# A change to a kernel

A Trainium2 kernel in raw Bass. Each change is traced through the code before it is run; then its result is given, and at the end why.

## The inputs

From the reference program:

~~~python
kernel_name = 'mk_conv_preact_d4_conv_nchw16_29c659'
~~~

The reference program's inputs, by name, type and shape:

~~~text
x: float32 [1, 16, 2048, 2048]
L0_conv_weights: float32 [15, 16, 16]
L0_conv_bias: float32 [15]
L1_conv_weights: float32 [15, 16, 16]
L1_conv_bias: float32 [15]
L2_conv_weights: float32 [15, 16, 16]
L2_conv_bias: float32 [15]
L3_conv_weights: float32 [15, 16, 16]
L3_conv_bias: float32 [15]
~~~

## The kernel

This version passes the check below. Parts that the changes do not touch are left out, as marked.

~~~python
from collections import namedtuple
from contextlib import ExitStack
import numpy as np
import concourse.bass as bass
from concourse import mybir
LAYERS = 4
CH = 16
BLK = 128
SUB = 8
GRP = BLK // SUB
CG = GRP // 4
GW = BLK + GRP
LOOK = 3
SLOTS = 4
ROWS = 6 * CH
FEATS = 5 * CH
EPS = 1e-5
U_, V_, E_, B_, P_, Q_ = (slice(CH * k, CH * k + CH) for k in range(6))
(D_DIA, D_GAM, D_TRACE, D_RHO, D_TOTAL, R_DIA, SWAP, R_GAM, SAME, S_DIA, S_GAM, ALL_TRACE, R_RHO, S_RHO,
 ALL_TOTAL) = range(15)
Step = namedtuple("Step", "t i j k kind tail slot par off group prev")
Step.__doc__ = """One mirrored pair of blocks (i, j) and (j, i).
t: its number; kind: 'diag' (i == j) or 'off'; k: (j - i) mod blocks; tail: the last steps, k = blocks / 2;
slot, par: load buffer and parity; off: off-diagonal steps before it; group: number of its column block j in order of use."""
def main_step(j, k, nb, prev=None):
    spj = nb // 2
    return Step(j * spj + k, (j + nb - k) % nb, j, k, "off" if k else "diag", False, k % SLOTS, k % 2,
                j * (spj - 1) + max(k - 1, 0), j, prev)
def tail_step(q, nb, prev=None):
    spj = nb // 2
    return Step(nb * spj + q, q + spj, q, spj, "off", True, q % SLOTS, q % 2, nb * (spj - 1) + q, nb + q, prev)
def walk(eng, nb, step):
    spj = nb // 2
    step(main_step(0, 0, nb))
    def column(j):
        for k in range(1, spj):
            step(main_step(j, k, nb, main_step(j, k - 1, nb)))
    column(0)
    step(main_step(1, 0, nb, main_step(0, spj - 1, nb)))
    with eng.Fori(1, nb - 1) as j:
        column(j)
        step(main_step(j + 1, 0, nb, main_step(j, spj - 1, nb)))
    column(nb - 1)
    for q in range(spj):
        step(tail_step(q, nb, tail_step(q - 1, nb) if q else main_step(nb - 1, spj - 1, nb)))
def ahead(s, nb):
    spj = nb // 2
    if s.tail:
        return tail_step(s.j + LOOK, nb) if s.j + LOOK < spj else None
    if s.k + LOOK < spj:
        return main_step(s.j, s.k + LOOK, nb)
    if isinstance(s.j, int) and s.j == nb - 1:
        return tail_step(s.k + LOOK - spj, nb)
    return main_step(s.j + 1, s.k + LOOK - spj, nb)
def constants(n):
    eye = np.eye
    ca = np.arange(BLK)
    sub = (ca[:, None] % SUB == np.arange(SUB)).astype(np.float32)
    chan = (ca[:, None] // SUB == np.arange(CH)).astype(np.float32)
# ... lines 60 to 64 left out
    part = np.arange(BLK)
    def gram_place(first):
        m = np.zeros((BLK, FEATS))
        m[:, first:first + CH] = chan / (4. * n * n)
        return m
    def channel_spread(first):
        m = np.zeros((FEATS, BLK))
        m[first:first + CH] = chan.T / 2
        return m
    pieces = {
        "ident": eye(BLK),
        "sub": sub,
        "half_chan": chan / 2,
        "mean": np.full((BLK, BLK), 1. / n),
        "gram_s": gram_place(3 * CH),
        "gram_t": gram_place(4 * CH),
        "feat_scale": np.broadcast_to(np.where(f < 3 * CH, 1. / n, -2. / n), (BLK, FEATS)),
        "blocks": ((f[:, None] // CH == f // CH) & (f >= 3 * CH)) | ((f[:, None] < 3 * CH) & (f < 3 * CH)),
        "energy": same_group * energy[r // CH],
# ... lines 84 to 102 left out
    pick_channel = np.tile(np.repeat(eye(CH), SUB, axis=1), (3, 1))
    pick_group = np.tile(np.repeat(eye(GRP), BLK, axis=1), (3, 1))
    return blob, where, pick_channel, pick_group
def build(nc, x, weights, biases, const_f32, const_channel, const_group, out, where):
    F32, BF16 = mybir.dt.float32, mybir.dt.bfloat16
    ALU, ACT, AX = mybir.AluOpType, mybir.ActivationFunctionType, mybir.AxisListType
    n = x.shape[2]
    nb = n // BLK
    spj = nb // 2
# ... lines 112 to 114 left out
    ds = bass.ds
# ... lines 116 to 120 left out
    with ctx:
        def sb(name, shape, dt=F32):
            return ctx.enter_context(nc.sbuf_tensor(name, shape, dt))
        def sem(name):
            return ctx.enter_context(nc.semaphore(name))
        TILE = CH * BLK
        xt = sb("xt", [BLK, SLOTS, TILE])
        yt = sb("yt", [BLK, SLOTS, TILE])
        st0 = sb("st0", [BLK, 2, GRP, GW])
        late = sb("late", [BLK, 6 * TILE])
        const = sb("const", [BLK, const_f32.shape[1]])
        both_slots = sb("both_slots", [BLK, max(2 * steps * CH, 2 * n)])
        row_slots = both_slots[:, 0:steps * CH]
        col_slots = both_slots[:, steps * CH:2 * steps * CH]
        shared = sb("shared", [BLK, 2, 4 * BLK])
        jsum, t_sb = shared[:, :, 0:nb * GRP], shared
        gram = sb("gram", [BLK, 2, BLK])
        dia = sb("dia", [BLK, nb, CH])
        lowrank = sb("lowrank", [112, 2, n], BF16)
        colterm = sb("colterm", [48, 2, n], BF16)
        moving = sb("moving", [112, 2 * 2 * GRP * BLK], BF16)
        wt = sb("wt", [CH, LAYERS, 15, CH])
        bias_sb = sb("bias_sb", [1, LAYERS, 15])
        beta = sb("beta", [1, LAYERS])
        brow = sb("brow", [1, LAYERS, ROWS])
        step_m = sb("step_m", [97, LAYERS, ROWS])
# ... lines 147 to 163 left out
        ones = sb("ones", [1, 256])
        st1 = late[:, 0:2 * GRP * GW].rearrange("p (s g w) -> p s g w", s=2, g=GRP)
        f1 = late[:, 0:nb * FEATS].rearrange("p (i f) -> p i f", f=FEATS)
        f1s = late[:, nb * FEATS:2 * nb * FEATS].rearrange("p (i f) -> p i f", f=FEATS)
        parts = late[0:112, 0:n].bitcast(BF16).rearrange("p (s n) -> p s n", s=2)
        at_b = 2 * GRP * GW
        wsize = LAYERS * 6 * ROWS
        place = [late[0:CH, at_b + m * wsize:at_b + (m + 1) * wsize].rearrange("p (l r o) -> p l r o", l=LAYERS, r=6)
                 for m in range(2)]
        spread = late[:, at_b:at_b + 2 * nb * GRP * SUB].rearrange("p (s v a) -> p s v a", s=2, a=SUB)
        terms = both_slots[0:112, 0:2 * n].rearrange("p (s n) -> p s n", s=2)
        at_c = at_b + 2 * wsize
        coef_d = late[0:FEATS, 3 * TILE:3 * TILE + SUB * BLK].rearrange("f (k c a) -> f k c a", k=SUB, c=CH)
        dterm = late[:, 5 * TILE:5 * TILE + n].rearrange("p (v a) -> p v a", a=SUB)
        masked = late[:, at_c:at_c + TILE]
        f2 = late[0:FEATS, 0:3 * n].rearrange("f (i a r g) -> f i a r g", a=SUB, r=3, g=GRP)
        wtmp = late[0:CH, at_c + TILE:at_c + TILE + 4 * LAYERS * CH].rearrange("p (k l o) -> p k l o", k=4, l=LAYERS)
        at_i = at_c + TILE + 4 * LAYERS * CH
        row_i, col_i = (late[:, at_i + m * nb * CH:at_i + (m + 1) * nb * CH].rearrange("p (i c) -> p i c", c=CH)
                        for m in range(2))
        gtmp = late[:, at_c:at_c + 2 * BLK].rearrange("p (k w) -> p k w", k=2)
        junk = [(shared[:, ch // 4, 256 + 64 * (ch % 4):320 + 64 * (ch % 4)] if ch < 8
                 else late[:, at_i + 64 * (ch - 8):at_i + 64 * (ch - 7)]).bitcast(BF16) for ch in range(CH)]
        st = [st0, st1]
        out_ij = [late[:, b * TILE:(b + 1) * TILE].rearrange("p (g b) -> p g b", g=GRP) for b in range(2)]
        out_ji = [late[:, (2 + b) * TILE:(3 + b) * TILE].rearrange("p (c a) -> p c a", c=CH) for b in range(2)]
        out_jit = late[:, 4 * TILE:5 * TILE].rearrange("p (q w) -> p q w", q=4)
        ps = ctx.enter_context(nc.psum_tensor("ps", [BLK, 8, 512], F32))
        def c(name):
            rows, at, width = where[name]
            return const[0:rows, at:at + width]
        ident, sub = c("ident"), c("sub")
        x_in = [sem(f"x_in{s}") for s in range(SLOTS)]
        y_in = [sem(f"y_in{s}") for s in range(SLOTS)]
        const_in, weights_in, lowrank_in = sem("const_in"), sem("weights_in"), sem("lowrank_in")
        onehot_set, zeroed = sem("onehot_set"), sem("zeroed")
        place_done, matrices_in, beta_done = sem("place_done"), sem("matrices_in"), sem("beta_done")
        yt_ready, yt_used, st_ready = sem("yt_ready"), sem("yt_used"), sem("st_ready")
        gram_step, gram_used = sem("gram_step"), sem("gram_used")
        rows_done, dia_masked, dia_done = sem("rows_done"), sem("dia_masked"), sem("dia_done")
        pool_own, dve_own = sem("pool_own"), sem("dve_own")
        rows_folded = sem("rows_folded")
        to_pe, from_pe = sem("to_pe"), sem("from_pe")
        f2_ready, f2_done, root_in, root_out = sem("f2_ready"), sem("f2_done"), sem("root_in"), sem("root_out")
        terms_ready = sem("terms_ready")
        terms_b, terms_a = sem("terms_b"), sem("terms_a")
        colterm_done, middle_done = sem("colterm_done"), sem("middle_done")
# ... lines 211 to 215 left out
        ji_stored = [sem(f"ji_stored{b}") for b in range(2)]
        def wait(eng, s, value):
            if not (isinstance(value, int) and value <= 0):
                eng.wait_ge(s, value)
        pass1_loads = steps // SLOTS
        def slot_turn(s):
            return s.t // SLOTS if isinstance(s.t, int) else s.j * (spj // SLOTS) + s.k // SLOTS
        def par_turn(s):
            return s.t // 2 if isinstance(s.t, int) else s.j * (spj // 2) + s.k // 2
        def ji_before(s):
            if s.tail:
                return nb * (spj // 2 - 1 + s.par) + s.j // 2
            return s.j * (spj // 2 - 1 + s.par) + (s.k - 1) // 2
        def gram_index(s):
            return nb * 2 + s.j if s.tail else 2 * s.j + (s.kind == "off")
        moved_sums = [row_slots[:, k * nb * GRP:(k + 1) * nb * GRP] for k in range(2)]
        block = ctx.enter_context(nc.Block())
        @block.sync
        def _(sp):
            sp.dma_start(const[:, :], const_f32).then_inc(const_in, 16)
            def held(v):
                if not isinstance(v, int):
                    sp.compute_val(v)
                return v
            def load1(s):
                sp.dma_start(yt[:, s.slot].rearrange("p (c b) -> p c b", c=CH),
                             x_rows[s.j, :, :, s.i, :]).then_inc(y_in[s.slot], 16)
                sp.dma_start(xt[:, s.slot].rearrange("p (c b) -> p c b", c=CH),
                             x_rows[s.i, :, :, s.j, :]).then_inc(x_in[s.slot], 16)
            def load2(s):
                sp.dma_start(yt[:, s.slot].rearrange("p (c b) -> p c b", c=CH),
                             x_rows[s.j, :, :, s.i, :]).then_inc(y_in[s.slot], 16)
                for a in range(SUB):
                    sp.dma_start(xt[a:BLK:SUB, s.slot].rearrange("p (g b) -> p g b", g=GRP),
                                 x_chan[:, s.i, a, :, s.j, :]).then_inc(x_in[s.slot], 16)
            first = [main_step(0, k, nb) for k in range(LOOK)]
            for s in first:
                load1(s)
            for layer in range(LAYERS):
                sp.dma_start(wt[:, layer], weights[layer].rearrange("k c o -> c k o")).then_inc(weights_in, 16)
                sp.dma_start(bias_sb[:, layer], biases[layer].rearrange("(z k) -> z k", z=1)).then_inc(weights_in, 16)
            sp.wait_ge(zeroed, 1)
            for p in range(2):
                for i in range(nb):
                    sp.dma_start(lowrank[0:48, p, i * BLK:(i + 1) * BLK], const_channel).then_inc(lowrank_in, 16)
                for q in range(2):
                    sp.dma_start(moving[64:112, (2 * p + q) * TILE:(2 * p + q + 1) * TILE],
                                 const_group).then_inc(lowrank_in, 16)
            def pass1(s):
                nxt = ahead(s, nb)
                if nxt:
                    nxt = nxt._replace(i=held(nxt.i), j=held(nxt.j))
                t, turned = held(s.t), held(2 * s.t)
                masked_count = held(s.prev.j + 1) if s.prev and s.prev.kind == "diag" else 0
                wait(sp, dia_masked, masked_count)
                wait(sp, st_ready, t)
                wait(sp, rows_done, t)
                wait(sp, yt_ready, turned)
                if nxt:
                    load1(nxt)
                else:
                    load2(first[s.t + LOOK - steps])
            walk(sp, nb, pass1)
            sp.wait_ge(place_done, 1)
            for m, dst in enumerate((step_m, step_mean)):
                for rb in range(6):
                    sp.dma_start(dst[rb * CH:(rb + 1) * CH], place[m][:, :, rb, :]).then_inc(matrices_in, 16)
            sp.wait_ge(beta_done, 1)
            sp.dma_start(step_mean[96:97], brow[:, :, :]).then_inc(matrices_in, 16)
            def store_ji(s):
                if s.kind == "off":
                    i, j = held(s.i), held(s.j)
                    wait(sp, ji_copied, held(4 * s.off + 4))
                    sp.dma_start(out_rows[j, :, :, i, :], out_ji[s.par]).then_inc(ji_stored[s.par], 16)
            def pass2(s):
                nxt = ahead(s, nb)
                if not s.prev:
                    sp.wait_ge(st_ready, steps)
                    sp.wait_ge(rows_done, steps)
                    sp.wait_ge(yt_ready, 2 * steps)
                if nxt:
                    nxt = nxt._replace(i=held(nxt.i), j=held(nxt.j))
                    wait(sp, yt2_used, held(4 * s.t))
                    load2(nxt)
                if s.prev:
                    store_ji(s.prev)
            walk(sp, nb, pass2)
            store_ji(tail_step(spj - 1, nb))
            for b in range(2):
                sp.wait_ge(ij_stored[b], 16 * SUB * steps // 2)
                sp.wait_ge(ji_stored[b], 16 * (nb * (spj // 2 - 1 + b) + spj // 2))
        @block.gpsimd
        def _(pool):
            own = [0]
            def link(ins):
                own[0] += 1
                ins.then_inc(pool_own, 1)
                pool.wait_ge(pool_own, own[0])
            pool.wait_ge(const_in, 16)
            for b in range(2):
                for k in range(2):
                    last = nc.gpsimd.tensor_copy(st[b][:, k, :, BLK:GW],
                                                 c("onehot").rearrange("p (g w) -> p g w", g=GRP))
            last.then_inc(onehot_set, 1)
            nc.gpsimd.memset(lowrank[:, :, :], 0.0)
            nc.gpsimd.memset(moving[:, :], 0.0).then_inc(zeroed, 1)
            def masked_diagonal(s):
                pool.wait_ge(x_in[s.slot], 16 * (slot_turn(s) + 1))
                wait(pool, dia_done, s.j)
                nc.gpsimd.tensor_tensor(masked.rearrange("p (c b) -> p c b", c=CH),
                                        xt[:, s.slot].rearrange("p (c b) -> p c b", c=CH),
                                        ident.unsqueeze(1).to_broadcast([BLK, CH, BLK]),
                                        ALU.mult).then_inc(dia_masked, 1)
            masked_diagonal(main_step(0, 0, nb))
            pool.wait_ge(weights_in, 16 * 2 * LAYERS)
            coefs, mean_coefs = place
            def w(k):
                return wt[:, :, k, :]
            def put(dst, a, b, op=ALU.add):
                link(nc.gpsimd.tensor_tensor(dst, a, b, op))
            def neg(dst, a):
                link(nc.gpsimd.tensor_scalar(dst, a, -1.0, None, ALU.mult))
            link(nc.gpsimd.memset(coefs, 0.0))
            link(nc.gpsimd.memset(mean_coefs, 0.0))
            UR, VR, ER, BR, PR, QR = range(6)
# ... lines 341 to 368 left out
            mb = mean_coefs
            def more(rb, cols, a, op=ALU.add):
                put(mb[:, :, rb, cols], mb[:, :, rb, cols], a, op)
            for rb, r, s_ in ((UR, R_RHO, S_RHO), (VR, R_GAM, S_GAM), (ER, R_DIA, S_DIA)):
# ... lines 373 to 385 left out
            link(nc.gpsimd.tensor_scalar(td, w(D_TOTAL), 1.0 / n, None, ALU.mult))
            more(ER, E_, td)
            own[0] += 1
            nc.gpsimd.tensor_tensor(mb[:, :, BR, E_], mb[:, :, BR, E_], td, ALU.subtract).then_inc(pool_own, 1)
            pool.wait_ge(pool_own, own[0])
            nc.gpsimd.memset(col[:, 7:8], 0.0).then_inc(place_done, 1)
            with pool.Fori(1, nb) as j:
                masked_diagonal(main_step(j, 0, nb))
            pool.wait_ge(rows_done, steps)
            slots = row_slots[:, 0:nb * spj * CH].rearrange("p (j k c) -> p j k c", j=nb, k=spj)
            tail = row_slots[:, nb * spj * CH:].rearrange("p (j c) -> p j c", c=CH)
            link(nc.gpsimd.tensor_copy(row_i, slots[:, :, 0]))
            for k in range(1, spj):
                nc.gpsimd.tensor_tensor(row_i[:, 0:nb - k], row_i[:, 0:nb - k], slots[:, k:nb, k], ALU.add)
                link(nc.gpsimd.tensor_tensor(row_i[:, nb - k:nb], row_i[:, nb - k:nb], slots[:, 0:k, k], ALU.add))
            nc.gpsimd.tensor_tensor(row_i[:, spj:nb], row_i[:, spj:nb], tail, ALU.add).then_inc(rows_folded, 1)
            pool.wait_ge(from_pe, 1)
            link(nc.gpsimd.memset(terms, 0.0))
            nc.gpsimd.memset(col[:, 6:7], 0.0).then_inc(terms_ready, 1)
            def store_ij(s):
                pool.wait_ge(out_done, 4 * s.t + 4)
                for a in range(SUB):
                    pool.dma_start(out_chan[:, s.i, a, :, s.j, :],
                                   out_ij[s.par][a:BLK:SUB]).then_inc(ij_stored[s.par], 16)
            walk(pool, nb, store_ij)
        @block.scalar
        def _(act):
            def row_sums(s):
                act.wait_ge(x_in[s.slot], 16 * (slot_turn(s) + 1))
                wait(act, rows_done, s.t)
                for ch in range(CH):
                    last = nc.scalar.activation(junk[ch], xt[:, s.slot, ch * BLK:(ch + 1) * BLK], ACT.Copy,
                                                accum_out=row_slots[:, ds(s.t * CH + ch, 1)])
                last.then_inc(rows_done, 1)
            walk(act, nb, row_sums)
            act.wait_ge(f2_ready, 1)
            for b in range(n // 512):
                for r in range(3):
                    last = nc.scalar.activation(f2[:, 4 * b:4 * b + 4, :, r].rearrange("f i a g -> f (i a) g"),
                                                ps[0:FEATS, 4 + b].rearrange("f (v g) -> f v g", g=GRP), ACT.Copy)
            last.then_inc(f2_done, 1)
            for layer in range(LAYERS):
                act.wait_ge(root_in, layer + 1)
                nc.scalar.activation(col[:, 4:5], col[:, 3:4], ACT.Sqrt).then_inc(root_out, 1)
            act.wait_ge(terms_ready, 1)
            for b in range(nb // 2):
                act.wait_ge(terms_b, b + 1)
                last = nc.scalar.activation(terms[0:48, :, b * 256:(b + 1) * 256],
                                            ps[0:48, b].rearrange("p (s n) -> p s n", s=2), ACT.Copy)
                last.then_inc(terms_a, 1)
            def column_terms(m, j):
                base = (m % 2) * (2 * TILE)
                for k in range(2):
                    last = nc.scalar.activation(
                        moving[0:48, ds(base + k * TILE, TILE)].rearrange("p (g b) -> p g b", g=GRP),
                        colterm[:, k, ds(j * BLK, BLK)].unsqueeze(1).to_broadcast([48, GRP, BLK]), ACT.Copy)
                last.then_inc(moving_ready, 1)
            def more_terms(s):
                if s.tail and 0 < s.j < spj - 1:
                    act.wait_ge(mix_ready, 4 * s.t)
                    column_terms(nb + s.j + 1, s.j + 1)
                elif s.tail and s.j == 0:
                    act.wait_ge(mix_ready, 4 * s.t)
                    column_terms(nb + 1, 1)
                elif s.k == 1 and not (isinstance(s.j, int) and s.j == 0):
                    act.wait_ge(mix_ready, 4 * spj * s.j)
                    if isinstance(s.j, int):
                        column_terms(nb, 0)
                    else:
                        column_terms(s.j + 1, s.j + 1)
            def copy_t(s, q):
                idx = 4 * s.t + q
                act.wait_ge(tmix_ready, idx + 1)
                wait(act, out_done, idx - 1)
                nc.scalar.activation(t_sb[:, q % 2], ps[:, 4 + q % 2], ACT.Copy).then_inc(t_copied, 1)
            def copy_ji(s, q):
                if s.kind == "diag":
                    return
                act.wait_ge(jit_turned, 4 * s.off + q + 1)
                wait(act, ji_stored[s.par], 16 * ji_before(s))
                nc.scalar.activation(
                    out_ji[s.par].rearrange("p c (a g) -> p g c a", g=GRP)[:, CG * q:CG * q + CG],
                    ps[:, 6 + q % 2].rearrange("p (g c a) -> p g c a", g=CG, c=CH), ACT.Copy).then_inc(ji_copied, 1)
            def pass2(s):
                for q in range(4):
                    if q or s.prev:
                        copy_t(s if q else s.prev, (q - 1) % 4)
                    if q == 3 or s.prev:
                        copy_ji(s if q == 3 else s.prev, (q - 3) % 4)
                    if q == 0:
                        more_terms(s)
# ... lines 477 to 487 left out
        def _(dve):
            own = [0]
            def link(ins):
                own[0] += 1
                ins.then_inc(dve_own, 1)
                dve.wait_ge(dve_own, own[0])
# ... lines 494 to 496 left out
            def form(s):
                dve.wait_ge(x_in[s.slot], 16 * (slot_turn(s) + 1))
                wait(dve, gram_step, s.t - 1)
                for h in range(2):
                    dve.wait_ge(yt_ready, 2 * s.t + h + 1)
# ... lines 502 to 508 left out
                    nc.vector.tensor_reduce(col_slots[:, ds(s.t * CH + 8 * h, 8)],
                                            ps[:, 2 * h:2 * h + 2].rearrange("p k (c b) -> p (k c) b", c=4),
                                            AX.X, ALU.add).then_inc(yt_used, 1)
            def take_gram(s):
                g = gram_index(s)
                dve.wait_ge(gram_step, s.t + 1)
                wait(dve, gram_used, g)
                bank = 4 + 2 * (s.par if s.tail else (s.kind == "off"))
                last = nc.vector.scalar_tensor_tensor(gram[:, :, :], ps[:, bank:bank + 2, 0:BLK],
                                                      1.0 if s.kind == "diag" else 2.0, gram[:, :, :],
                                                      ALU.mult, ALU.add)
                if s.kind == "off":
                    part = ps[:, bank:bank + 2, BLK:GW]
                    dst = jsum[:, :, ds(s.j * GRP, GRP)]
                    last = tt(dst, part, dst, ALU.add) if s.tail else nc.vector.tensor_copy(dst, part)
                last.then_inc(gram_used, 1)
            def ends_group(s):
                return s.kind == "diag" or s.tail or s.k == spj - 1
            def pass1(s):
                form(s)
                if s.prev and ends_group(s.prev):
                    take_gram(s.prev)
                if s.k == 2 and not s.tail:
                    dve.wait_ge(dia_masked, s.j + 1)
                    nc.vector.tensor_reduce(dia[:, ds(s.j, 1), :].rearrange("p i c -> p (i c)"),
                                            masked.rearrange("p (c b) -> p c b", c=CH),
                                            AX.X, ALU.add).then_inc(dia_done, 1)
            walk(dve, nb, pass1)
            dve.wait_ge(yt_used, 2 * steps)
            dve.wait_ge(rows_done, steps)
            slots = col_slots[:, 0:nb * spj * CH].rearrange("p (j k c) -> p j k c", j=nb, k=spj)
            tail = col_slots[:, nb * spj * CH:].rearrange("p (j c) -> p j c", c=CH)
            link(nc.vector.tensor_copy(col_i, slots[:, :, 0]))
            for k in range(1, spj):
                tt(col_i[:, 0:nb - k], col_i[:, 0:nb - k], slots[:, k:nb, k], ALU.add)
                link(tt(col_i[:, nb - k:nb], col_i[:, nb - k:nb], slots[:, 0:k, k], ALU.add))
            link(tt(col_i[:, spj:nb], col_i[:, spj:nb], tail, ALU.add))
# ... lines 546 to 548 left out
            nc.vector.tensor_copy(brow[:, :, 0:4 * CH],
                                  beta[:, :].unsqueeze(2).to_broadcast([1, LAYERS, 4 * CH])).then_inc(beta_done, 1)
            take_gram(tail_step(spj - 1, nb))
            dve.wait_ge(gram_used, groups)
            link(nc.vector.memset(rs[:, :, :], 0.0))
            link(nc.vector.memset(normed[:, :], 0.0))
            nc.vector.memset(normed[96:97, FEATS:FEATS + 1], 1.0)
            nc.vector.memset(ones[:, :], 1.0)
            nc.vector.memset(m80[:, :, :], 0.0)
            link(nc.vector.memset(mean_row[:, :], 0.0))
            dve.wait_ge(matrices_in, 16 * 13)
            dve.wait_ge(rows_folded, 1)
            width = nb * GRP
            for k, op in enumerate((ALU.subtract, ALU.add)):
                v = moved_sums[k]
                link(tt(v, jsum[:, 0], jsum[:, 1], op))
                last = tt(spread[:, k], v.unsqueeze(2).to_broadcast([BLK, width, SUB]),
                          sub.unsqueeze(1).to_broadcast([BLK, width, SUB]), ALU.mult)
            last.then_inc(to_pe, 1)
            for k in range(2):
                g3 = gtmp[:, k].rearrange("p (c a) -> p c a", c=CH)
                link(tt(g3, gram[:, k].rearrange("p (c a) -> p c a", c=CH),
                        sub.unsqueeze(1).to_broadcast([BLK, CH, SUB]), ALU.mult))
                link(nc.vector.tensor_reduce(rs[:, k, (3 + k) * CH:(4 + k) * CH], g3, AX.X, ALU.add))
            dve.wait_ge(from_pe, 1)
            for k, own_side in enumerate((row_i, col_i)):
                link(tt(f1[:, :, k * CH:(k + 1) * CH], own_side[:, :, :],
                        ps[:, k, 0:nb * CH].rearrange("p (i c) -> p i c", c=CH), ALU.add))
            link(nc.vector.tensor_scalar(f1[:, :, 0:2 * CH], f1[:, :, 0:2 * CH], 1.0 / n, None, ALU.mult))
            dve.wait_ge(dia_done, nb)
            nc.vector.tensor_copy(f1[:, :, 2 * CH:3 * CH], dia[:, :, :]).then_inc(to_pe, 1)
            dve.wait_ge(to_pe, 2)
            dve.wait_ge(from_pe, 2)
            link(nc.vector.tensor_copy(means[:, :], ps[:, 2, 0:3 * CH]))
# ... lines 583 to 592 left out
            tt(f1s, f1, c("feat_scale").unsqueeze(1).to_broadcast([BLK, nb, FEATS]),
               ALU.mult).then_inc(to_pe, 1)
            link(nc.vector.tensor_copy(state[:, 0:FEATS], c("state")))
            link(nc.vector.tensor_copy(state_t[:, :], c("state_t")))
            dve.wait_ge(from_pe, 3)
            link(nc.vector.tensor_copy(state[:, FEATS:], ps[0:ROWS, 0, 0:1]))
            link(nc.vector.tensor_copy(m_col[:, :], ps[0:FEATS, 0, 1:2]))
            tt(phi[:, :], ps[0:FEATS, 3, 0:FEATS], c("blocks"), ALU.mult).then_inc(to_pe, 1)
            pe_in, pe_out = 4, 3
            for layer in range(LAYERS):
# ... lines 603 to 605 left out
                link(tt(prod[:, :], state[:, 0:FEATS], ps[0:ROWS, 1, 0:FEATS], ALU.mult))
                nc.vector.tensor_reduce(col[:, 2:3], prod[:, :], AX.X, ALU.add).then_inc(to_pe, 1)
                dve.wait_ge(from_pe, pe_out + 2)
                nc.vector.tensor_scalar(col[:, 3:4], ps[0:ROWS, 2, 0:1], EPS, None, ALU.add).then_inc(root_in, 1)
                dve.wait_ge(root_out, layer + 1)
                link(nc.vector.reciprocal(col[:, 5:6], col[:, 4:5]))
# ... lines 612 to 639 left out
            for k in range(2):
                last = tt(kron[:, k], ps[:, k, 0:CH].unsqueeze(2).to_broadcast([BLK, CH, SUB]),
                          sub.unsqueeze(1).to_broadcast([BLK, CH, SUB]), ALU.mult)
            last.then_inc(to_pe, 1)
            dve.wait_ge(from_pe, pe_out + 2)
            tt(dterm, ps[:, 3, 0:width].unsqueeze(2).to_broadcast([BLK, width, SUB]),
               sub.unsqueeze(1).to_broadcast([BLK, width, SUB]), ALU.mult).then_inc(to_pe, 1)
            dve.wait_ge(terms_ready, 1)
            for b in range(nb // 2):
# ... lines 649 to 651 left out
            link(last)
            dve.wait_ge(terms_a, nb // 2)
            for keep in ("keep_mid", "keep_low"):
                link(nc.vector.tensor_copy(parts, terms))
                link(nc.vector.scalar_tensor_tensor(terms, parts, c(keep)[0:112], terms, ALU.mult, ALU.add))
            dve.wait_ge(lowrank_in, 16 * (2 * nb + 4))
            nc.vector.tensor_copy(colterm[:, :, :], terms[0:48]).then_inc(colterm_done, 1)
            nc.vector.tensor_copy(lowrank[64:112], terms[64:112]).then_inc(middle_done, 1)
            dve.wait_ge(middle_done, 1)
            dve.wait_ge(colterm_done, 1)
            def form2(s, q):
                idx = 4 * s.t + q
                if q == 0:
                    dve.wait_ge(x_in[s.slot], 16 * (pass1_loads + SUB * (slot_turn(s) + 1)))
                dve.wait_ge(yt2_ready, idx + 1)
                wait(dve, mix_ready, idx - 3)
                for k, op in enumerate((ALU.add, ALU.subtract)):
                    last = tt(st0[:, k, CG * q:CG * q + CG, 0:BLK],
                              xt[:, s.slot, q * 512:(q + 1) * 512].rearrange("p (g b) -> p g b", g=CG),
                              ps[:, q % 2].rearrange("p (g b) -> p g b", g=CG), op)
                last.then_inc(yt2_used, 1)
            def combine(s, q):
# ... lines 674 to 676 left out
                if q == 0:
                    wait(dve, ij_stored[s.par], 16 * SUB * par_turn(s))
                s_prod = ps[:, 2 + q % 2].rearrange("p (g b) -> p g b", g=CG)
                t_prod = t_sb[:, q % 2].rearrange("p (g b) -> p g b", g=CG)
                dst = out_ij[s.par][:, CG * q:CG * q + CG]
                first = tt(dst, s_prod, t_prod, ALU.add)
                if s.kind == "diag":
                    first.then_inc(diag_own, 1)
                    if q == 3:
                        wait(dve, jit_turned, 4 * s.off)
                    dve.wait_ge(diag_own, 4 * s.j + q + 1)
                    flat = late[:, s.par * TILE + CG * q * BLK:s.par * TILE + CG * (q + 1) * BLK]
# ... lines 689 to 698 left out
            def pass2(s):
                for q in range(4):
                    form2(s, q)
                    if q >= 2 or s.prev:
                        combine(s if q >= 2 else s.prev, (q - 2) % 4)
# ... lines 704 to 707 left out
        def _(pe):
            mm = nc.tensor.matmul
            pe.wait_ge(const_in, 16)
            def turn(s):
                pe.wait_ge(y_in[s.slot], 16 * (slot_turn(s) + 1))
                for h in range(2):
                    wait(pe, yt_used, 2 * s.t + h - 1)
                    for ch in range(8 * h, 8 * h + 8):
                        last = nc.tensor.transpose(ps[:, ch // 4, (ch % 4) * BLK:(ch % 4 + 1) * BLK],
                                                   yt[:, s.slot, ch * BLK:(ch + 1) * BLK], ident)
                    last.then_inc(yt_ready, 1)
            def grams(s):
                g = gram_index(s)
                opens = s.kind == "diag" or s.tail or s.k == 1
                closes = s.kind == "diag" or s.tail or s.k == spj - 1
                bank = 4 + 2 * (s.par if s.tail else (s.kind == "off"))
                pe.wait_ge(st_ready, s.t + 1)
                if opens and s.kind == "off":
                    pe.wait_ge(gram_used, g - 1)
                width = BLK if s.kind == "diag" else GW
                for k in range(2):
                    for grp in range(GRP):
                        last = mm(ps[:, bank + k, 0:width], st[s.par][:, k, grp, 0:BLK], st[s.par][:, k, grp, 0:width],
                                  start=opens and grp == 0, stop=closes and grp == GRP - 1)
                last.then_inc(gram_step, 1)
            def pass1(s):
                turn(s)
                if s.prev:
                    grams(s.prev)
            walk(pe, nb, pass1)
            grams(tail_step(spj - 1, nb))
            one = ones[0:1, 0:1]
            pe.wait_ge(gram_used, groups)
            pe.wait_ge(to_pe, 1)
            for k in range(2):
                for i in range(nb):
                    last = mm(ps[:, k, i * CH:(i + 1) * CH],
                              spread[:, k, i * GRP:(i + 1) * GRP].rearrange("p g a -> p (g a)"),
                              c("half_chan"), start=True, stop=True)
            last.then_inc(from_pe, 1)
            pe.wait_ge(to_pe, 2)
            for i in range(nb):
                last = mm(ps[:, 2, 0:3 * CH], c("mean"), f1[:, i, 0:3 * CH], start=i == 0, stop=i == nb - 1)
            last.then_inc(from_pe, 1)
            pe.wait_ge(to_pe, 3)
            mm(ps[0:ROWS, 0, 0:1], mean_row[:, :], one, start=True, stop=True)
            mm(ps[0:FEATS, 0, 1:2], m80[:, 0], one, start=True, stop=True)
# ... lines 755 to 758 left out
            mm(cov, c("gram_t"), rs[:, 1], start=False, stop=False)
            mm(cov, m80[:, 1], m80[:, 0], start=False, stop=True).then_inc(from_pe, 1)
            for i in range(nb):
                last = nc.tensor.transpose(ps[0:FEATS, 4 + i // 4, (i % 4) * BLK:(i % 4 + 1) * BLK], f1[:, i], ident)
            last.then_inc(f2_ready, 1)
            pe_in = 4
            for layer in range(LAYERS):
                pe.wait_ge(to_pe, pe_in)
                mm(ps[0:ROWS, 0, 0:1], c("centre"), state[:, FEATS:], start=True, stop=True)
                mm(ps[0:ROWS, 1, 0:FEATS], state_t[:, :], phi[:, :], start=True, stop=True).then_inc(from_pe, 1)
                pe.wait_ge(to_pe, pe_in + 1)
                mm(ps[0:ROWS, 2, 0:1], c("energy"), col[:, 2:3], start=True, stop=False)
                mm(ps[0:ROWS, 2, 0:1], c("energy_mean"), col[:, 1:2], start=False, stop=True).then_inc(from_pe, 1)
                pe.wait_ge(to_pe, pe_in + 2)
                mm(ps[0:ROWS, 3, 0:FEATS], step_m[0:ROWS, layer], normed[0:ROWS, 0:FEATS], start=True, stop=True)
                mm(ps[0:ROWS, 3, FEATS:FEATS + 1], step_mean[:, layer], normed[:, FEATS:], start=True, stop=True)
                mm(ps[0:1, 2, 256:256 + ROWS], normed[:, FEATS:], step_mean[:, layer], start=True, stop=True)
                mm(ps[0:FEATS, 0, 256:256 + ROWS], normed[0:ROWS, 0:FEATS], step_m[0:ROWS, layer],
                   start=True, stop=True).then_inc(from_pe, 1)
                pe_in += 3
            pe.wait_ge(to_pe, pe_in)
            mm(ps[:, 0, 0:CH], c("spread_p"), state_t[:, P_], start=True, stop=True)
            mm(ps[:, 1, 0:CH], c("spread_q"), state_t[:, Q_], start=True, stop=True)
# ... lines 782 to 805 left out
            def turn2(s, q):
                if q == 0:
                    pe.wait_ge(y_in[s.slot], 16 * (pass1_loads + slot_turn(s) + 1))
                wait(pe, yt2_used, 4 * s.t + q - 1)
                rows = yt[:, s.slot].rearrange("p (v g) -> p g v", g=GRP)
                for g in range(CG):
                    last = nc.tensor.transpose(ps[:, q % 2, g * BLK:(g + 1) * BLK], rows[:, CG * q + g], ident)
                last.then_inc(yt2_ready, 1)
            def mix(s, q):
                idx = 4 * s.t + q
                pe.wait_ge(yt2_used, idx + 1)
                pe.wait_ge(moving_ready, s.group + 1)
                wait(pe, out_done, idx - 1)
                base = (s.group % 2) * (2 * TILE)
                for k, done in ((1, tmix_ready), (0, mix_ready)):
                    dst = ps[:, 2 + 2 * k + q % 2]
                    mm(dst, lowrank[:, k, ds(s.i * BLK, BLK)], moving[:, ds(base + k * TILE + q * 512, 512)],
                       start=True, stop=False)
                    mm(dst, kron[:, k].rearrange("p c a -> p (c a)"), st0[:, k, CG * q:CG * q + CG, 0:BLK],
                       start=False, stop=True).then_inc(done, 1)
            def turn_back(s, q):
                if s.kind == "diag":
                    if q == 3:
                        wait(pe, ji_copied, 4 * s.off)
                    return
                pe.wait_ge(out_done, 4 * s.t + q + 1)
                if s.k > 1 or q > 1:
                    pe.wait_ge(ji_copied, 4 * s.off + q - 1)
                for g in range(CG):
                    last = nc.tensor.transpose(ps[:, 6 + q % 2, g * BLK:(g + 1) * BLK],
                                               out_jit[:, q, g * BLK:(g + 1) * BLK], ident)
                last.then_inc(jit_turned, 1)
            def pass2(s):
                for q in range(4):
                    turn2(s, q)
                    if q or s.prev:
                        mix(s if q else s.prev, (q - 1) % 4)
                    if q == 3 or s.prev:
                        turn_back(s if q == 3 else s.prev, (q - 3) % 4)
# ... lines 845 to 849 left out
def kernel(x, **inputs):
# ... lines 851 to 854 left out
    def dram(name, a):
        arrays[name] = a
        aps[name] = nc.dram_tensor(name, a.shape, mybir.dt.from_np(a.dtype), kind="ExternalInput").ap()
        return aps[name]
# ... lines 859 to 866 left out
    out = nc.dram_tensor("out", x.shape, mybir.dt.float32, kind="ExternalOutput").ap()
# ... lines 868 to 871 left out
~~~

## The check

Each version is built for the chip and then run in the instruction-level simulator with its race detector on. The run must end, and the outputs must be finite and agree with the reference within bounds. A version can fail by a data race, a semaphore race, a deadlock, NaN or inf, wrong values, a read of memory that it has not written, or a refusal by the build. The simulator fills memory that was never written with NaN and refuses most reads of bytes that still belong to an earlier tile. The race detector takes semaphore waits and drains, with what follows from them, as order. Queue order serves between TensorE's matmuls and transposes, except in the row-tile case below; on another engine it does not order a compute instruction's write after an earlier compute instruction's read, whatever the distance. It also counts as data races, when nothing orders them, two engines on one PSUM bank and 32-partition quadrant, reads included; two matmuls from different row tiles of one tiling mode into one bank and quadrant; and two Pool instructions in which different Q7 cores both read or both write the same 16 partitions, the cores being counted from each operand's start partition. A wait on an engine's compute instruction covers its earlier compute instructions. Most reads of SBUF or PSUM bytes last written under another tensor's name are refused, padding included.

## Change 1, to the kernel above

~~~diff
--- before.py
+++ after.py
@@ -74,7 +74,7 @@
     pieces = {
         "ident": eye(BLK),
         "sub": sub,
-        "half_chan": chan / 2,
+        "chan": chan,
         "mean": np.full((BLK, BLK), 1. / n),
         "gram_s": gram_place(3 * CH),
         "gram_t": gram_place(4 * CH),
@@ -133,11 +133,14 @@
         row_slots = both_slots[:, 0:steps * CH]
         col_slots = both_slots[:, steps * CH:2 * steps * CH]
         shared = sb("shared", [BLK, 2, 4 * BLK])
-        jsum, t_sb = shared[:, :, 0:nb * GRP], shared
+        jsum, t_sb = shared[:, 0, 0:nb * GRP], shared
+        yrow = shared[:, 1, 0:nb * CH]
         gram = sb("gram", [BLK, 2, BLK])
         dia = sb("dia", [BLK, nb, CH])
         lowrank = sb("lowrank", [112, 2, n], BF16)
-        colterm = sb("colterm", [48, 2, n], BF16)
+        colbuf = sb("colbuf", [BLK, 2, max(n, TILE)], BF16)
+        colterm = colbuf[0:48, :, 0:n]
+        ysum = colbuf[:, :, 0:TILE].bitcast(F32).rearrange("p s w -> p (s w)")
         moving = sb("moving", [112, 2 * 2 * GRP * BLK], BF16)
         wt = sb("wt", [CH, LAYERS, 15, CH])
         bias_sb = sb("bias_sb", [1, LAYERS, 15])
@@ -170,7 +173,7 @@
         wsize = LAYERS * 6 * ROWS
         place = [late[0:CH, at_b + m * wsize:at_b + (m + 1) * wsize].rearrange("p (l r o) -> p l r o", l=LAYERS, r=6)
                  for m in range(2)]
-        spread = late[:, at_b:at_b + 2 * nb * GRP * SUB].rearrange("p (s v a) -> p s v a", s=2, a=SUB)
+        spread = late[:, at_b:at_b + nb * GRP * SUB].rearrange("p (v a) -> p v a", a=SUB)
         terms = both_slots[0:112, 0:2 * n].rearrange("p (s n) -> p s n", s=2)
         at_c = at_b + 2 * wsize
         coef_d = late[0:FEATS, 3 * TILE:3 * TILE + SUB * BLK].rearrange("f (k c a) -> f k c a", k=SUB, c=CH)
@@ -181,6 +184,8 @@
         at_i = at_c + TILE + 4 * LAYERS * CH
         row_i, col_i = (late[:, at_i + m * nb * CH:at_i + (m + 1) * nb * CH].rearrange("p (i c) -> p i c", c=CH)
                         for m in range(2))
+        at_y = at_i + max(2 * nb * CH, 8 * BLK // 2)
+        yrow_tail = late[:, at_y:at_y + spj * CH]
         gtmp = late[:, at_c:at_c + 2 * BLK].rearrange("p (k w) -> p k w", k=2)
         junk = [(shared[:, ch // 4, 256 + 64 * (ch % 4):320 + 64 * (ch % 4)] if ch < 8
                  else late[:, at_i + 64 * (ch - 8):at_i + 64 * (ch - 7)]).bitcast(BF16) for ch in range(CH)]
@@ -200,7 +205,8 @@
         place_done, matrices_in, beta_done = sem("place_done"), sem("matrices_in"), sem("beta_done")
         yt_ready, yt_used, st_ready = sem("yt_ready"), sem("yt_used"), sem("st_ready")
         gram_step, gram_used = sem("gram_step"), sem("gram_used")
-        rows_done, dia_masked, dia_done = sem("rows_done"), sem("dia_masked"), sem("dia_done")
+        rows_done, pool_read, dia_done = sem("rows_done"), sem("pool_read"), sem("dia_done")
+        yrows_done = sem("yrows_done")
         pool_own, dve_own = sem("pool_own"), sem("dve_own")
         rows_folded = sem("rows_folded")
         to_pe, from_pe = sem("to_pe"), sem("from_pe")
@@ -228,7 +234,6 @@
             return s.j * (spj // 2 - 1 + s.par) + (s.k - 1) // 2
         def gram_index(s):
             return nb * 2 + s.j if s.tail else 2 * s.j + (s.kind == "off")
-        moved_sums = [row_slots[:, k * nb * GRP:(k + 1) * nb * GRP] for k in range(2)]
         block = ctx.enter_context(nc.Block())
         @block.sync
         def _(sp):
@@ -266,8 +271,9 @@
                 if nxt:
                     nxt = nxt._replace(i=held(nxt.i), j=held(nxt.j))
                 t, turned = held(s.t), held(2 * s.t)
-                masked_count = held(s.prev.j + 1) if s.prev and s.prev.kind == "diag" else 0
-                wait(sp, dia_masked, masked_count)
+                wait(sp, pool_read, nb * spj if s.tail else t)
+                if s.tail:
+                    wait(sp, yrows_done, nb + s.j if s.j else 0)
                 wait(sp, st_ready, t)
                 wait(sp, rows_done, t)
                 wait(sp, yt_ready, turned)
@@ -313,9 +319,7 @@
                 pool.wait_ge(pool_own, own[0])
             pool.wait_ge(const_in, 16)
             for b in range(2):
-                for k in range(2):
-                    last = nc.gpsimd.tensor_copy(st[b][:, k, :, BLK:GW],
-                                                 c("onehot").rearrange("p (g w) -> p g w", g=GRP))
+                last = nc.gpsimd.tensor_copy(st[b][:, 0, :, BLK:GW], c("onehot").rearrange("p (g w) -> p g w", g=GRP))
             last.then_inc(onehot_set, 1)
             nc.gpsimd.memset(lowrank[:, :, :], 0.0)
             nc.gpsimd.memset(moving[:, :], 0.0).then_inc(zeroed, 1)
@@ -325,8 +329,22 @@
                 nc.gpsimd.tensor_tensor(masked.rearrange("p (c b) -> p c b", c=CH),
                                         xt[:, s.slot].rearrange("p (c b) -> p c b", c=CH),
                                         ident.unsqueeze(1).to_broadcast([BLK, CH, BLK]),
-                                        ALU.mult).then_inc(dia_masked, 1)
-            masked_diagonal(main_step(0, 0, nb))
+                                        ALU.mult).then_inc(pool_read, 1)
+            def add_mirrored(s):
+                pool.wait_ge(y_in[s.slot], 16 * (slot_turn(s) + 1))
+                pool.wait_ge(pool_read, s.t)
+                whole = yt[:, s.slot]
+                if s.k == 1:
+                    wait(pool, yrows_done, s.j)
+                    nc.gpsimd.tensor_copy(ysum, whole).then_inc(pool_read, 1)
+                else:
+                    nc.gpsimd.tensor_tensor(ysum, ysum, whole, ALU.add).then_inc(pool_read, 1)
+            def pass1(s):
+                if s.kind == "diag":
+                    masked_diagonal(s)
+                elif not s.tail:
+                    add_mirrored(s)
+            walk(pool, nb, pass1)
             pool.wait_ge(weights_in, 16 * 2 * LAYERS)
             coefs, mean_coefs = place
             def w(k):
@@ -389,9 +407,8 @@
             nc.gpsimd.tensor_tensor(mb[:, :, BR, E_], mb[:, :, BR, E_], td, ALU.subtract).then_inc(pool_own, 1)
             pool.wait_ge(pool_own, own[0])
             nc.gpsimd.memset(col[:, 7:8], 0.0).then_inc(place_done, 1)
-            with pool.Fori(1, nb) as j:
-                masked_diagonal(main_step(j, 0, nb))
             pool.wait_ge(rows_done, steps)
+            pool.wait_ge(yrows_done, nb + spj)
             slots = row_slots[:, 0:nb * spj * CH].rearrange("p (j k c) -> p j k c", j=nb, k=spj)
             tail = row_slots[:, nb * spj * CH:].rearrange("p (j c) -> p j c", c=CH)
             link(nc.gpsimd.tensor_copy(row_i, slots[:, :, 0]))
@@ -413,10 +430,26 @@
             def row_sums(s):
                 act.wait_ge(x_in[s.slot], 16 * (slot_turn(s) + 1))
                 wait(act, rows_done, s.t)
+                if s.tail or s.k == 1:
+                    wait(act, yrows_done, nb + s.j if s.tail and s.j else nb - 1 if s.tail else s.j)
                 for ch in range(CH):
                     last = nc.scalar.activation(junk[ch], xt[:, s.slot, ch * BLK:(ch + 1) * BLK], ACT.Copy,
                                                 accum_out=row_slots[:, ds(s.t * CH + ch, 1)])
                 last.then_inc(rows_done, 1)
+                if s.prev and not s.prev.tail and (s.kind == "diag" or s.tail):
+                    act.wait_ge(rows_done, s.t + 1)
+                    act.wait_ge(pool_read, s.t if s.kind == "diag" else nb * spj)
+                    mirrored_sums(ysum, yrow, s.prev.j)
+                if s.tail:
+                    act.wait_ge(rows_done, s.t + 1)
+                    act.wait_ge(yrows_done, nb + s.j)
+                    act.wait_ge(y_in[s.slot], 16 * (slot_turn(s) + 1))
+                    mirrored_sums(yt[:, s.slot], yrow_tail, s.j)
+            def mirrored_sums(src, dst, j):
+                for ch in range(CH):
+                    last = nc.scalar.activation(junk[ch], src[:, ch * BLK:(ch + 1) * BLK], ACT.Copy,
+                                                accum_out=dst[:, ds(j * CH + ch, 1)])
+                last.then_inc(yrows_done, 1)
             walk(act, nb, row_sums)
             act.wait_ge(f2_ready, 1)
             for b in range(n // 512):
@@ -518,8 +551,8 @@
                                                       1.0 if s.kind == "diag" else 2.0, gram[:, :, :],
                                                       ALU.mult, ALU.add)
                 if s.kind == "off":
-                    part = ps[:, bank:bank + 2, BLK:GW]
-                    dst = jsum[:, :, ds(s.j * GRP, GRP)]
+                    part = ps[:, bank, BLK:GW]
+                    dst = jsum[:, ds(s.j * GRP, GRP)]
                     last = tt(dst, part, dst, ALU.add) if s.tail else nc.vector.tensor_copy(dst, part)
                 last.then_inc(gram_used, 1)
             def ends_group(s):
@@ -529,13 +562,14 @@
                 if s.prev and ends_group(s.prev):
                     take_gram(s.prev)
                 if s.k == 2 and not s.tail:
-                    dve.wait_ge(dia_masked, s.j + 1)
+                    dve.wait_ge(pool_read, s.j * spj + 1)
                     nc.vector.tensor_reduce(dia[:, ds(s.j, 1), :].rearrange("p i c -> p (i c)"),
                                             masked.rearrange("p (c b) -> p c b", c=CH),
                                             AX.X, ALU.add).then_inc(dia_done, 1)
             walk(dve, nb, pass1)
             dve.wait_ge(yt_used, 2 * steps)
             dve.wait_ge(rows_done, steps)
+            dve.wait_ge(yrows_done, nb + spj)
             slots = col_slots[:, 0:nb * spj * CH].rearrange("p (j k c) -> p j k c", j=nb, k=spj)
             tail = col_slots[:, nb * spj * CH:].rearrange("p (j c) -> p j c", c=CH)
             link(nc.vector.tensor_copy(col_i, slots[:, :, 0]))
@@ -557,23 +591,20 @@
             nc.vector.memset(m80[:, :, :], 0.0)
             link(nc.vector.memset(mean_row[:, :], 0.0))
             dve.wait_ge(matrices_in, 16 * 13)
-            dve.wait_ge(rows_folded, 1)
             width = nb * GRP
-            for k, op in enumerate((ALU.subtract, ALU.add)):
-                v = moved_sums[k]
-                link(tt(v, jsum[:, 0], jsum[:, 1], op))
-                last = tt(spread[:, k], v.unsqueeze(2).to_broadcast([BLK, width, SUB]),
-                          sub.unsqueeze(1).to_broadcast([BLK, width, SUB]), ALU.mult)
-            last.then_inc(to_pe, 1)
+            tt(spread, jsum.unsqueeze(2).to_broadcast([BLK, width, SUB]),
+               sub.unsqueeze(1).to_broadcast([BLK, width, SUB]), ALU.mult).then_inc(to_pe, 1)
+            link(tt(yrow[:, 0:spj * CH], yrow[:, 0:spj * CH], yrow_tail, ALU.add))
+            tt(col_i.rearrange("p i c -> p (i c)"), col_i.rearrange("p i c -> p (i c)"), yrow, ALU.subtract)
             for k in range(2):
                 g3 = gtmp[:, k].rearrange("p (c a) -> p c a", c=CH)
                 link(tt(g3, gram[:, k].rearrange("p (c a) -> p c a", c=CH),
                         sub.unsqueeze(1).to_broadcast([BLK, CH, SUB]), ALU.mult))
                 link(nc.vector.tensor_reduce(rs[:, k, (3 + k) * CH:(4 + k) * CH], g3, AX.X, ALU.add))
             dve.wait_ge(from_pe, 1)
-            for k, own_side in enumerate((row_i, col_i)):
-                link(tt(f1[:, :, k * CH:(k + 1) * CH], own_side[:, :, :],
-                        ps[:, k, 0:nb * CH].rearrange("p (i c) -> p i c", c=CH), ALU.add))
+            dve.wait_ge(rows_folded, 1)
+            tt(f1[:, :, 0:CH], row_i, yrow.rearrange("p (i c) -> p i c", c=CH), ALU.add)
+            link(tt(f1[:, :, CH:2 * CH], col_i, ps[:, 0, 0:nb * CH].rearrange("p (i c) -> p i c", c=CH), ALU.add))
             link(nc.vector.tensor_scalar(f1[:, :, 0:2 * CH], f1[:, :, 0:2 * CH], 1.0 / n, None, ALU.mult))
             dve.wait_ge(dia_done, nb)
             nc.vector.tensor_copy(f1[:, :, 2 * CH:3 * CH], dia[:, :, :]).then_inc(to_pe, 1)
@@ -655,7 +686,7 @@
                 link(nc.vector.tensor_copy(parts, terms))
                 link(nc.vector.scalar_tensor_tensor(terms, parts, c(keep)[0:112], terms, ALU.mult, ALU.add))
             dve.wait_ge(lowrank_in, 16 * (2 * nb + 4))
-            nc.vector.tensor_copy(colterm[:, :, :], terms[0:48]).then_inc(colterm_done, 1)
+            nc.vector.tensor_copy(colterm, terms[0:48]).then_inc(colterm_done, 1)
             nc.vector.tensor_copy(lowrank[64:112], terms[64:112]).then_inc(middle_done, 1)
             dve.wait_ge(middle_done, 1)
             dve.wait_ge(colterm_done, 1)
@@ -724,8 +755,8 @@
                 pe.wait_ge(st_ready, s.t + 1)
                 if opens and s.kind == "off":
                     pe.wait_ge(gram_used, g - 1)
-                width = BLK if s.kind == "diag" else GW
                 for k in range(2):
+                    width = BLK if s.kind == "diag" or k else GW
                     for grp in range(GRP):
                         last = mm(ps[:, bank + k, 0:width], st[s.par][:, k, grp, 0:BLK], st[s.par][:, k, grp, 0:width],
                                   start=opens and grp == 0, stop=closes and grp == GRP - 1)
@@ -739,11 +770,9 @@
             one = ones[0:1, 0:1]
             pe.wait_ge(gram_used, groups)
             pe.wait_ge(to_pe, 1)
-            for k in range(2):
-                for i in range(nb):
-                    last = mm(ps[:, k, i * CH:(i + 1) * CH],
-                              spread[:, k, i * GRP:(i + 1) * GRP].rearrange("p g a -> p (g a)"),
-                              c("half_chan"), start=True, stop=True)
+            for i in range(nb):
+                last = mm(ps[:, 0, i * CH:(i + 1) * CH], spread[:, i * GRP:(i + 1) * GRP].rearrange("p g a -> p (g a)"),
+                          c("chan"), start=True, stop=True)
             last.then_inc(from_pe, 1)
             pe.wait_ge(to_pe, 2)
             for i in range(nb):
~~~

### Trace

1. The hunks in order.
 - Constant `half_chan` becomes `chan`.
 - `jsum` shrinks to `shared[:, 0, 0:nb*GRP]`; `yrow` is `shared[:, 1, 0:nb*CH]`; `colterm` and the new f32 `ysum` are views of `colbuf`.
 - `spread` loses its k dimension; `yrow_tail` is in `late` at `at_y`.
 - `dia_masked` becomes `pool_read`; `yrows_done` is new; `moved_sums` goes.
 - SP pass 1 waits on `pool_read` and, in the tail, on `yrows_done`.
 - One-hot columns are written for k=0 only.
 - Pool walks pass 1 with `masked_diagonal` and `add_mirrored` ahead of the coefficients; its later Fori goes, and a `yrows_done` wait comes in.
 - ACT gains `mirrored_sums`.
 - DVE: `take_gram` slices, the dia wait, a `yrows_done` wait, the fold rewritten, `rows_folded` waited on later.
 - PE: width BLK for k=1; one half of the spread matmuls.

2. Arithmetic. jsum for k=0 gives, through `chan`, the column sums of x plus the row sums of y. `yrow` holds y's row sums, so `col_i - yrow + ps` leaves the column sums and `row_i + yrow` the row sums. The diagonal is in neither jsum nor ysum, and the slots hold it. The tail adds to blocks 0..spj-1, which is `yrow[:, 0:spj*CH]`. The values agree.

3. Space and shapes, with nb=16 (n=2048) as the case tried. TILE=2048, so `colbuf` is [128, 2, 2048] bf16, contiguous, and the bitcast gives 2048 f32. It takes 8192 bytes, as `colterm` did. In `late`, at_b=4608, at_c=9216, at_i=11520, at_y=12032, and yrow_tail ends at 12160 of 12288. The `shared` junk starts at column 256 and yrow ends at 256. Neither `yrow` nor `yrow_tail` overlaps the junk. PE no longer reads `st[b][:, 1, :, BLK:GW]`, so leaving it unwritten is harmless there.

4. Does Pool accumulate safely into `ysum`? Step (j,1) waits for `pool_read` at s.t and `yrows_done` at j. ACT reaches yrows j after reading ysum for column j-1. Steps k≥2 wait `pool_read` ≥ t, the completion of the preceding Pool op. At t=1 the wait is 1 (the diagonal); at (5,1), t=41, the waits are 41 and 5; at (15,7), t=127. Read after write is covered.

5. Could ACT deadlock or reuse junk early? At diagonal step (j,0), ACT writes junk in `row_sums`, waits rows_done s.t+1, then pool_read ≥ j*spj, then writes junk again; this makes yrows j. Step (j,1) waits for yrows j before its junk. Tail q=0 waits nb-1=15, does its sums, makes yrows 16, waits 16, and makes 17. Tail q=1 waits 17. The last makes 24 = nb+spj. Pool's (j,1) needs only ACT work that depends on Pool steps below j*spj, so there is no cycle.

6. Are SP loads safe? At step t it loads t+3 into the slot of t-1 and waits pool_read ≥ t. Tail q waits nb+q, which covers the ACT read of yt for tail q-1. Pass 2's first load overwrites slot 3, read by the last tail sum, with no direct yrows wait; but SP passed `beta_done`, whose DVE copy is issued after `dve.wait_ge(yrows_done, nb + spj)`. Closed by that line.

7. `colterm` shares bytes with `ysum`. DVE writes it after the yrows wait of 24, so Pool's writes and ACT's reads are over. Both lie under the name colbuf.

8. `col_i` and `row_i` overlay ACT's junk 8 to 15. DVE and Pool each wait yrows 24 before the first write. `yrow` and `yrow_tail` are complete by then too. `tt(col_i ...)` is not linked itself, but the linked instructions behind it cover it before f1 reads col_i, since a wait on an engine's compute instruction covers its earlier compute instructions.

9. What did the removed early `dve.wait_ge(rows_folded, 1)` guard? Two things. The first was `moved_sums` writing over `row_slots`, and that is gone. The second lies in the Pool stream:
 `nc.gpsimd.tensor_tensor(row_i[:, spj:nb], row_i[:, spj:nb], tail, ALU.add).then_inc(rows_folded, 1)`
 `pool.wait_ge(from_pe, 1)`
 `link(nc.gpsimd.memset(terms, 0.0))`
 `tail` is `row_slots[:, nb*spj*CH:]`, columns 2048 to 2175 of `both_slots`. `terms` is `both_slots[0:112, 0:2*n]`, columns 0 to 4095. The memset overwrites what the last add reads, on partitions 0 to 111. At smaller nb the start 8·nb² still lies below 256·nb.

10. Is the add complete when the memset issues? Pool does not wait on the add itself: it is not linked, and `pool_own` is not waited on in between. In the old code DVE waited rows_folded before `to_pe` 1, so `from_pe` 1 implied a finished add. Now `to_pe` 1 comes from the `spread` multiply, issued after `matrices_in` 208; from_pe 1 follows from PE. DVE's wait on rows_folded sits after `dve.wait_ge(from_pe, 1)`, too late.

11. Does another path close it? `matrices_in` comes from SP after `place_done`, which Pool increments before the row fold, and from `beta_done`, which DVE increments without hearing of Pool's fold. `gram_used`, which PE waits on, is DVE's. No path carries rows_folded to from_pe 1. Could Pool's order serve instead? The Trainium skill's GPSIMD reference says that consecutive Pool instructions are not a barrier between the Q7 cores, and the check gives no order to a compute instruction's write after an earlier compute instruction's read on such an engine. The two accesses are therefore unordered. The earlier folds are linked, so only the last add is exposed.

12. Other removals. DVE's reads of `col_slots`, also under `terms`, are linked before `to_pe` 1. DVE reads `row_i` after its moved rows_folded wait. Parts of form, combine and the constants are left out, and the finding does not rest on them.

13. Weighing. Steps 2 to 8 close. Steps 9 to 11 leave Pool's final `tail` read against its own `terms` memset with no ordering wait on any schedule, so the race detector should report it, and nothing ahead of it fails. The forecast is a data race.

Verdict before the run: it fails with a data race (chance of passing: 5 in 100).

### Result

The version failed with a data race.

~~~text
RaceCondition: Single-core race (core 0)
WRITE(both_slots) without proper synchronization with prior op READ(both_slots) which is Pool instruction #215, but this WRITE is only synchronized with Pool instructions through #214.
Prior Instruction I-1599 :  PL TensorTensor wait:S[pool_own]>=68 out=[dt.float32@late_set+11648:[[12288, 128], [1, 128]]] in=[dt.float32@late_set+11648:[[12288, 128], [1, 128]], dt.float32@both_slots_set+2048:[[4352, 128], [1, 128]]] op=AluOpType.add  update:S[rows_folded]++1
Current Instruction I-1601 :  PL Memset wait:S[from_pe]>=1 out=[dt.float32@both_slots_set:[[4352, 112], [1, 4096]]] mode=Const constant=0  update:S[pool_own]++1
~~~

## Trying a fix

Steps 9 to 11 found it. Pool instruction #215, I-1599, reads `tail` at both_slots+2048 and increments rows_folded. I-1601 is the `terms` memset over columns 0 to 4095; its from_pe wait reaches Pool only through #214. Pool must wait for rows_folded itself.

~~~diff
--- before.py
+++ after.py
@@ -418,4 +418,5 @@
             nc.gpsimd.tensor_tensor(row_i[:, spj:nb], row_i[:, spj:nb], tail, ALU.add).then_inc(rows_folded, 1)
             pool.wait_ge(from_pe, 1)
+            pool.wait_ge(rows_folded, 1)
             link(nc.gpsimd.memset(terms, 0.0))
             nc.gpsimd.memset(col[:, 6:7], 0.0).then_inc(terms_ready, 1)
~~~

The last add is the only increment of rows_folded, so a count of 1 proves it complete before the memset is issued. The add waits on nothing that follows it, so no deadlock arises, and no space is added. DVE's reads of `col_slots` are linked before to_pe 1, which from_pe 1 carries to Pool. The remaining risk is a second fault in later overlays or left-out lines that this race hid; the rewritten folds appear covered by linked waits. Chance of passing: 88 in 100.

The patched version passed the check.

The patched version passed, which confirms that Pool's own wait on `rows_folded` orders the last add before the `terms` memset; it was not run on a chip. The order through #214 that the message names comes from Pool's own wait for `pool_own` at 68, which stands on the add, and not from the `from_pe` wait, as the try has it. The patch removes the reported race with a completion wait. All of the change stays, and only a possible overlap of that add and memset is given up. Moving DVE's `rows_folded` wait back ahead of `to_pe` 1 would also order them, but would hold PE's spread matmuls behind Pool's fold.

## Why change 1 failed

The deciding rule is the check's: on an engine other than TensorE, queue order does not put a compute instruction's write after an earlier compute instruction's read. Before the change, DVE's `dve.wait_ge(rows_folded, 1)` stood ahead of `to_pe` 1, so `from_pe` 1 implied a finished add.

On a chip the GPSIMD page makes harm unlikely. Every operand here starts at partition 0, so each core serves the same 16 partitions in both instructions and begins the memset only after finishing its share of the add. The page's stale-read warning concerns partitions written by a different core. By that page only the checker objects; not run on a chip.

The trace in hindsight. Steps 9 to 11 decided it, and what they say of the add and the memset holds. Step 9's count of two is short: the old wait also ordered DVE's read of `row_i` after Pool's fold, which step 12 takes up. The message confirms step 3's `at_i` and the width of `late`, and step 9's columns: `late` offset 11648 is 11520+128, and the tail starts at 2048 for 128 columns under a memset of 4096. Step 11's page, "not a barrier between the Q7 cores", does not reach this pair, whose operands all start at partition 0; the check's rule alone carries that step. The patched version keeps the code behind steps 2 to 8, so its pass in the simulator settles those doubts there, step 2's arithmetic included, which leaned on the left-out part of form. No second fault was named.

To carry over. When a change moves a wait later on one engine, list every other engine that relied on it through a chain of semaphores, and check that each buffer reuse, even on the engine that raised the semaphore, still has a completion wait or an explicit drain ahead of it; among compute instructions, queue order serves instead only between TensorE's, except for two matmuls from different row tiles of one tiling mode into one PSUM bank and quadrant.
